# A change to a kernel

A Trainium2 kernel in Tile. Each change is traced through the code before it is run; then its result is given, and at the end why.

## The inputs

The reference program's inputs, by name, type and shape:

~~~text
L0_attn_x: float32 [16, 256, 128]
L0_attn_ln_g: float32 [128]
L0_attn_ln_b: float32 [128]
L0_attn_w_qkv: float32 [1024, 128]
L0_attn_w_out: float32 [128, 512]
L0_ffn_router_w: float32 [128, 8]
L0_ffn_router_b: float32 [8]
L0_ffn_sw1: float32 [128, 256]
L0_ffn_sb1: float32 [256]
L0_ffn_sw2: float32 [256, 128]
L0_ffn_sb2: float32 [128]
L0_ffn_rw1: float32 [8, 128, 256]
L0_ffn_rb1: float32 [8, 256]
L0_ffn_rw2: float32 [8, 256, 128]
L0_ffn_rb2: float32 [8, 128]
L1_attn_ln_w: float32 [128]
L1_attn_ln_b: float32 [128]
L1_attn_uv_w: float32 [640, 128]
L1_attn_uv_b: float32 [640]
L1_attn_gamma: float32 [2, 128]
L1_attn_beta: float32 [2, 128]
L1_attn_w: float32 [127]
L1_attn_o_w: float32 [128, 256]
L1_attn_o_b: float32 [128]
L1_ffn_gate_w: float32 [32, 128]
L1_ffn_gate_bias: float32 [32]
L1_ffn_expert_gate: float32 [32, 64, 128]
L1_ffn_expert_up: float32 [32, 64, 128]
L1_ffn_expert_down: float32 [32, 128, 64]
L1_ffn_shared_gate: float32 [128, 128]
L1_ffn_shared_up: float32 [128, 128]
L1_ffn_shared_down: float32 [128, 128]
~~~

## The kernel

This version passes the check below. Parts that the changes do not touch are left out, as marked.

~~~python
import math
from contextlib import ExitStack
import numpy as np
import concourse.bass as bass
import concourse.tile as tile
from concourse import mybir
from concourse.masks import make_identity
from concourse._compat import with_exitstack
F32 = mybir.dt.float32
I32 = mybir.dt.int32
U32 = mybir.dt.uint32
AF = mybir.ActivationFunctionType
ALU = mybir.AluOpType
AX = mybir.AxisListType
PSUM = bass.MemoryType.PSUM
P = 128
B, N, D = 16, 256, 128
T = B * N
G = 512
NG = T // G
NC = G // P
HEADS, DH = 8, 64
E0, H0 = 8, 256
E1, I1 = 32, 64
NGRP = 4
GE = E1 // NGRP
RT = 256
NT0 = 2 * T // RT + E0 - 1
W0 = 2 * H0 + 2
EPS = 1e-5
NEG = -3.4028234663852886e38
TAKEN = -(2.0 ** 127)
ROUTED = 2.5
VEC = {}
# ... lines 35 to 37 left out
NVEC = sum(k for _, k in VEC.values())
@with_exitstack
def two_layers(ctx: ExitStack, tc: tile.TileContext, a: dict, out: bass.AP):
    nc = tc.nc
    x_d = a["x"]
    const = ctx.enter_context(tc.tile_pool(name="const", bufs=1))
    keep = ctx.enter_context(tc.tile_pool(name="keep", bufs=NG))
    small = ctx.enter_context(tc.tile_pool(name="small", bufs=4))
    ps = ctx.enter_context(tc.tile_pool(name="ps", bufs=1, space=PSUM))
    rows = ctx.enter_context(tc.tile_pool(name="rows", bufs=2, space=bass.MemoryType.DRAM))
    banks = {"s": 2, "t": 2, "o": 1, "mm": 3}
    turn = [["mm"], 0]
    def bank(tag, name):
        return ps.tile([P, G], F32, tag=tag, name=name, bufs=banks[tag])
    def mm_tile(name):
        tags, n = turn
        turn[1] += 1
        return bank(tags[n % len(tags)], name)
    def acc_tile(name):
        return bank("t", name)
    def load(name, shape, src=None, eng=None, pool=const):
        t = pool.tile(shape, F32, tag=name, name=name)
        (eng or nc.scalar).dma_start(out=t, in_=a[name] if src is None else src)
        return t
    xs = []
    for g in range(NG):
        xg = const.tile([P, NC, D], F32, tag=f"x{g}", name=f"x{g}")
        xs.append(xg)
    x_r = x_d.rearrange("(g c p) d -> g p c d", p=P, c=NC)
    nc.sync.dma_start(out=xs[0], in_=x_r[0])
    vec = load("vec", [P, NVEC])
    first = ExitStack()
    w_a = first.enter_context(tc.tile_pool(name="w_a", bufs=1))
    wv = load("wv", [P, 512], pool=w_a)
    wqk = load("wqk", [P, 512], pool=w_a)
    wqks = load("wqks", [P, 512], pool=w_a)
    cosq = load("cosq", [P, N], pool=w_a, eng=nc.sync)
    sinq = load("sinq", [P, N], pool=w_a, eng=nc.sync)
    cosk = load("cosk", [P, N], pool=w_a, eng=nc.sync)
    sink = load("sink", [P, N], pool=w_a, eng=nc.sync)
    mask = load("mask", [P, 2, N], pool=w_a, eng=nc.sync)
    wo = load("wo", [P, 4, D], pool=w_a)
    rtw = load("rtw", [P, E0])
    rtb = load("rtb", [P, NC, E0], src=a["rtb"].partition_broadcast(P))
    tie0 = load("tie0", [P, E0 * E0], src=a["tie0"].partition_broadcast(P))
    for g in range(1, NG):
        nc.sync.dma_start(out=xs[g], in_=x_r[g])
    upper = load("upper", [P, P])
    steps = load("steps", [P, T // RT], src=a["steps"].partition_broadcast(P))
    tiles = load("tiles", [P, NT0], src=a["tiles"].partition_broadcast(P))
    sw1 = load("sw1", [P, H0])
    sw2 = load("sw2", [P, 2, D])
    rb2 = load("rb2", [E0, D])
    gtw = load("gtw", [P, E1])
    gtb = load("gtb", [P, NC, E1], src=a["gtb"].partition_broadcast(P))
    tieg = load("tieg", [P, NGRP * NGRP], src=a["tieg"].partition_broadcast(P))
    def col(name, i=0):
        at = VEC[name][0] + i
        return vec[:, at : at + 1]
    ident = const.tile([P, P], F32, tag="ident", name="ident")
    make_identity(nc, ident)
    mhalf = const.tile([P, NC], F32, tag="mhalf", name="mhalf")
    nc.gpsimd.memset(mhalf, -0.5)
    ones = const.tile([P, P], F32, tag="ones", name="ones")
    nc.gpsimd.memset(ones, 1.0)
    xn_all = w_a.tile([P, NG * NC, D], F32, tag="xn_all", name="xn_all")
    rk_all = const.tile([P, NG * NC, E0], F32, tag="rk_all", name="rk_all")
    pr_all = const.tile([P, NG * NC, E0], F32, tag="pr_all", name="pr_all")
    w0_all = const.tile([P, NG * NC, E0], F32, tag="w0_all", name="w0_all")
    slot_w = const.tile([P, 2, NG * NC], F32, tag="slot_w", name="slot_w")
    slot_at = const.tile([P, 2, NG * NC], U32, tag="slot_at", name="slot_at")
    tile_off = const.tile([P, NT0], I32, tag="tile_off", name="tile_off")
    x_rows = rows.tile([NT0 * RT, D], F32, tag="x_rows", name="x_rows", bufs=1)
    y_rows = rows.tile([NT0 * RT, D], F32, tag="y_rows", name="y_rows", bufs=1)
    def normalise(dst, src, name):
        st = small.tile([P, NC, 6], F32, tag="bst", name=f"bst_{name}")
        mv = small.tile([P, NC, 2], F32, tag="bmv", name=f"bmv_{name}")
        for c in range(NC):
            nc.vector.bn_stats(out=st[:, c, :], in_=src[:, c, :])
        for c in range(NC):
            nc.vector.bn_aggr(out=mv[:, c, :], in_=st[:, c, :])
        ve = small.tile([P, NC], F32, tag="bve", name=f"bve_{name}")
        nc.vector.tensor_scalar(ve, mv[:, :, 1], EPS, None, ALU.add)
        rs = small.tile([P, NC], F32, tag="brs", name=f"brs_{name}")
        nc.gpsimd.tensor_tensor(rs, ve, mhalf, ALU.pow)
        for c in range(NC):
            nc.vector.tensor_scalar(
                dst[:, c, :], src[:, c, :], mv[:, c, 0:1], rs[:, c : c + 1], ALU.subtract, ALU.mult
            )
        return mv[:, :, 1], rs
    def normalise_again(dst, src, var, rs, name):
        ve = small.tile([P, NC], F32, tag="bve2", name=f"bve2_{name}")
        nc.vector.tensor_tensor(ve, rs, rs, ALU.mult)
        nc.vector.tensor_tensor(ve, ve, var, ALU.mult)
        nc.vector.tensor_scalar(ve, ve, EPS, None, ALU.add)
        r2 = small.tile([P, NC], F32, tag="brs2", name=f"brs2_{name}")
        nc.gpsimd.tensor_tensor(r2, ve, mhalf, ALU.pow)
        for c in range(NC):
            nc.vector.tensor_scalar(dst[:, c, :], src[:, c, :], r2[:, c : c + 1], None, ALU.mult)
    def transposed(src, name):
        t = mm_tile(name)
        for c in range(NC):
            nc.tensor.transpose(t[:, c * P : (c + 1) * P], src[:, c, :], ident)
        return t
    def weights_transposed(w, n, pool, name):
        t = mm_tile(f"{name}_ps")
        for c in range(NC):
            nc.tensor.transpose(t[:n, c * P : (c + 1) * P], w[:, c, :], ident)
        s = pool.tile([n, G], F32, tag=name, name=name)
        nc.vector.tensor_copy(s, t[:n, :])
        return s
    def stored(wT, n, name):
        d = rows.tile([n, G], F32, tag=f"rows{n}", name=f"rows_{name}")
        nc.sync.dma_start(out=d, in_=wT)
        return d
    def before(rank, v, tie, n, name):
        v_o = v.unsqueeze(2).to_broadcast([P, NC, n, n])
        v_i = v.unsqueeze(3).to_broadcast([P, NC, n, n])
        gt = small.tile([P, NC, n, n], F32, tag=f"gt{n}", name=f"gt_{name}")
        eq = small.tile([P, NC, n, n], F32, tag=f"eq{n}", name=f"eq_{name}")
        nc.vector.tensor_tensor(gt, v_o, v_i, ALU.is_gt)
        nc.vector.tensor_tensor(eq, v_o, v_i, ALU.is_equal)
        nc.vector.tensor_tensor(
            eq.rearrange("p c i j -> p c (i j)"),
            eq.rearrange("p c i j -> p c (i j)"),
            tie.unsqueeze(1).to_broadcast([P, NC, n * n]),
            ALU.mult,
        )
        nc.vector.tensor_tensor(gt, gt, eq, ALU.add)
        nc.vector.tensor_reduce(rank, gt, AX.X, ALU.add)
    def route0(g, xnT):
        ps_r = mm_tile(f"rt_{g}")
        ps_r = ps_r[:, : NC * E0].rearrange("p (c e) -> p c e", e=E0)
        for c in range(NC):
            nc.tensor.matmul(ps_r[:, c, :], xnT[:, c * P : (c + 1) * P], rtw, start=True, stop=True)
        lg = small.tile([P, NC, E0], F32, tag="lg", name=f"lg_{g}")
        nc.vector.tensor_tensor(lg, ps_r, rtb, ALU.add)
        mx = small.tile([P, NC], F32, tag="rmx", name=f"rmx_{g}")
        nc.vector.tensor_reduce(mx, lg, AX.X, ALU.max)
        nc.vector.tensor_tensor(lg, lg, mx.unsqueeze(2).to_broadcast([P, NC, E0]), ALU.subtract)
        pr = pr_all[:, g * NC : (g + 1) * NC, :]
        nc.scalar.activation(pr, lg, AF.Exp)
        sm = small.tile([P, NC], F32, tag="rsm", name=f"rsm_{g}")
        nc.vector.tensor_reduce(sm, pr, AX.X, ALU.add)
        nc.vector.reciprocal(sm, sm)
        nc.vector.tensor_tensor(pr, pr, sm.unsqueeze(2).to_broadcast([P, NC, E0]), ALU.mult)
        before(rk_all[:, g * NC : (g + 1) * NC, :], pr, tie0, E0, f"r0_{g}")
    scattered = []
    def places0(wk):
        nch = NG * NC
        fl = lambda t: t.rearrange("p n e -> p (n e)")
        top, sel = (wk.tile([P, nch, E0], F32, tag=f"m{i}", name=f"m{i}", bufs=1) for i in range(2))
        nc.vector.tensor_scalar(fl(sel), fl(rk_all), 2.0, None, ALU.is_lt)
        nc.vector.tensor_scalar(fl(top), fl(rk_all), 0.0, None, ALU.is_equal)
        nc.vector.tensor_tensor(fl(w0_all), fl(sel), fl(pr_all), ALU.mult)
        acc = sel
        for i in range(5):
            k = 1 << i
            nxt = wk.tile([P, nch, E0], F32, tag=f"cum{i % 2}", name=f"cum{i}", bufs=1)
            nc.vector.tensor_copy(nxt[:, :k, :], acc[:, :k, :])
            nc.vector.tensor_tensor(nxt[:, k:, :], acc[:, k:, :], acc[:, : nch - k, :], ALU.add)
            acc = nxt
        ex = wk.tile([P, nch, E0], F32, tag="ex", name="ex", bufs=1)
        nc.vector.tensor_tensor(ex, acc, sel, ALU.subtract)
        pos_ps = mm_tile("pos_ps")[:, : nch * E0]
        nc.tensor.matmul(pos_ps, upper, fl(sel), start=True, stop=False)
        nc.tensor.matmul(pos_ps, ones, fl(ex), start=False, stop=True)
        cnt = mm_tile("cnt_ps")[:, :E0]
        nc.tensor.matmul(cnt, ones, acc[:, nch - 1, :], start=True, stop=True)
        ns = T // RT
        full = wk.tile([P, E0, ns], F32, tag="full", name="full", bufs=1)
        nc.vector.tensor_tensor(
            full, cnt.unsqueeze(2).to_broadcast([P, E0, ns]), steps.unsqueeze(1).to_broadcast([P, E0, ns]), ALU.is_gt
        )
        used = wk.tile([P, E0], F32, tag="used", name="used", bufs=1)
        nc.vector.tensor_reduce(used, full, AX.X, ALU.add)
        low = wk.tile([P, E0, E0], F32, tag="low", name="low", bufs=1)
        nc.vector.tensor_tensor(
            low, used.unsqueeze(1).to_broadcast([P, E0, E0]), tie0.rearrange("p (i j) -> p i j", j=E0), ALU.mult
        )
        begin = wk.tile([P, E0], F32, tag="begin", name="begin", bufs=1)
        nc.vector.tensor_reduce(begin, low, AX.X, ALU.add)
        row0 = wk.tile([P, E0], F32, tag="row0", name="row0", bufs=1)
        nc.vector.tensor_scalar(row0, begin, float(RT), None, ALU.mult)
        pos = wk.tile([P, nch, E0], F32, tag="pos", name="pos", bufs=1)
        nc.vector.tensor_tensor(
            pos, pos_ps.rearrange("p (n e) -> p n e", e=E0), row0.unsqueeze(1).to_broadcast([P, nch, E0]), ALU.add
        )
        nc.vector.tensor_tensor(fl(sel), fl(sel), fl(top), ALU.subtract)
        for s, m in enumerate((top, sel)):
            at = wk.tile([P, nch, E0], F32, tag="at", name=f"at{s}", bufs=1)
            nc.vector.tensor_tensor(at, m, pos, ALU.mult)
            atr = wk.tile([P, nch], F32, tag="atr", name=f"atr{s}", bufs=1)
            nc.vector.tensor_reduce(atr, at, AX.X, ALU.add)
            nc.vector.tensor_copy(slot_at[:, s, :], atr)
        for s, m in enumerate((top, sel)):
            nc.vector.tensor_tensor(m, m, pr_all, ALU.mult)
            nc.vector.tensor_reduce(slot_w[:, s, :], m, AX.X, ALU.add)
        le = wk.tile([P, NT0, E0], F32, tag="le", name="le", bufs=1)
        nc.vector.tensor_tensor(
            le, begin.unsqueeze(1).to_broadcast([P, NT0, E0]), tiles.unsqueeze(2).to_broadcast([P, NT0, E0]), ALU.is_le
        )
        ex_t = wk.tile([P, NT0], F32, tag="ex_t", name="ex_t", bufs=1)
        nc.vector.tensor_reduce(ex_t, le, AX.X, ALU.add)
        nc.vector.tensor_scalar(ex_t, ex_t, -1.0, None, ALU.add)
        off = wk.tile([P, NT0], F32, tag="off", name="off", bufs=1)
        nc.vector.tensor_scalar(off, ex_t, float(P), None, ALU.mult)
        nc.vector.tensor_copy(tile_off, off)
    def scatter0(chunks, behind):
        with tc.issue_after(behind.ins):
            for n in chunks:
                for s in range(2):
                    ins = nc.gpsimd.indirect_dma_start(
                        out=x_rows, out_offset=bass.IndirectOffsetOnAxis(ap=slot_at[:, s, n : n + 1], axis=0),
                        in_=xn_all[:, n, :], in_offset=None, bounds_check=NT0 * RT - 1, oob_is_err=True,
                    )
                    if scattered:
                        tc.declare_no_dep(ins.ins, group="places", reason="no two of them write the same row")
                    tc.add_to_no_dep_group("places", ins.ins)
                    scattered.append(ins)
    yTs, xnTs, again = [], [], {}
    with first as pa:
        wk = pa.enter_context(tc.tile_pool(name="wkA", bufs=2))
        gate = [None]
        def routed(g):
            with tc.issue_after(gate[0].ins) if gate[0] is not None else ExitStack():
                xn = xn_all[:, g * NC : (g + 1) * NC, :]
                again[g] = normalise(xn, xs[g], f"a{g}")
            t = transposed(xn, f"xnT_{g}")
            xnT = keep.tile([P, G], F32, tag="xnT", name=f"xnTs_{g}")
            nc.scalar.copy(xnT, t)
            route0(g, xnT)
            xnTs.append(xnT)
        xhTs0, vs, oTs, heads = {}, {}, {}, {}
        def prepare(g):
            xh = wk.tile([P, NC, D], F32, tag="xh", name=f"xh_{g}", bufs=1)
            normalise_again(xh, xn_all[:, g * NC : (g + 1) * NC, :], *again[g], f"b{g}")
            t = transposed(xh, f"xhT_{g}")
            xhT = wk.tile([P, G], F32, tag="xhT", name=f"xhTs_{g}")
            nc.scalar.activation(xhT, t, AF.Identity, bias=col("ln_b"), scale=col("ln_g"))
            xhTs0[g] = xhT
            vs[g] = wk.tile([P, NC, 512], F32, tag="v", name=f"v_{g}")
        def values(g, c):
            pv = mm_tile(f"pv_{g}_{c}")
            nc.tensor.matmul(pv, xhTs0[g][:, c * P : (c + 1) * P], wv, start=True, stop=True)
            nc.scalar.copy(vs[g][:, c, :], pv)
        def over(t):
            return t.unsqueeze(1).to_broadcast([P, 2, N])
        last_add = [None]
        def rotated(n):
            g, hp = divmod(n, 4)
            h = slice(hp * P, (hp + 1) * P)
            pq = mm_tile(f"pq_{g}_{hp}")
            nc.tensor.matmul(pq, wqk[:, h], xhTs0[g], start=True, stop=True)
            pw = mm_tile(f"pw_{g}_{hp}")
            nc.tensor.matmul(pw, wqks[:, h], xhTs0[g], start=True, stop=True)
            got = []
            for what, cs, sn in (("q", cosq, sinq), ("k", cosk, sink)):
                r = wk.tile([P, 2, N], F32, tag=f"rot{what}", name=f"{what}_{g}_{hp}", bufs=3)
                s = wk.tile([P, 2, N], F32, tag="rots", name=f"s{what}_{g}_{hp}", bufs=3)
                nc.vector.tensor_tensor(r, pq.rearrange("p (b n) -> p b n", n=N), over(cs), ALU.mult)
                nc.vector.tensor_tensor(s, pw.rearrange("p (b n) -> p b n", n=N), over(sn), ALU.mult)
                last_add[0] = nc.gpsimd.tensor_tensor(r, r, s, ALU.add)
                got.append(r)
            heads[n] = got
        def scores(s):
            q, k = heads[s // 2]
            b = s % 2
            pr = wk.tile([P, 2, 2, N], F32, tag="pr", name=f"p_{s}", bufs=4)
            mx = small.tile([P, 4], F32, tag="amx", name=f"mx_{s}")
            nm = small.tile([P, 4], F32, tag="anm", name=f"nm_{s}")
            sm = small.tile([P, 4], F32, tag="asm", name=f"sm_{s}")
            sp = [bank("s", f"s_{s}_{h}").rearrange("p (i j) -> p i j", j=N) for h in range(2)]
            for i in range(2):
                for h in range(2):
                    rows = slice(h * DH, (h + 1) * DH)
                    nc.tensor.matmul(
                        sp[h][:, i, :], q[rows, b, i * P : (i + 1) * P], k[rows, b, :], start=True, stop=True
                    )
            for h in range(2):
                for i in range(2):
                    nc.vector.tensor_tensor_reduce(
                        out=pr[:, h, i, :], in0=sp[h][:, i, :], in1=mask[:, i, :], scale=1.0, scalar=NEG,
                        op0=ALU.add, op1=ALU.max, accum_out=mx[:, 2 * h + i : 2 * h + i + 1],
                    )
                gate[0] = nc.vector.tensor_scalar(nm[:, 2 * h : 2 * h + 2], mx[:, 2 * h : 2 * h + 2], -1.0, None, ALU.mult)
            for h in range(2):
                for i in range(2):
                    row = pr[:, h, i, :]
                    n = 2 * h + i
                    nc.scalar.activation(
                        row, row, AF.Exp, bias=nm[:, n : n + 1], scale=1.0, accum_out=sm[:, n : n + 1]
                    )
            nc.vector.reciprocal(sm, sm)
            for h in range(2):
                for i in range(2):
                    row = pr[:, h, i, :]
                    nc.vector.tensor_scalar(row, row, sm[:, 2 * h + i : 2 * h + i + 1], None, ALU.mult)
            return pr
        def turned0(s, pr):
            pT = wk.tile([P, 2, 2, N], F32, tag="pT", name=f"pT_{s}")
            for h in range(2):
                tp = bank("t", f"t_{s}_{h}")
                for j in range(2):
                    for i in range(2):
                        at = j * N + i * P
                        nc.tensor.transpose(tp[:, at : at + P], pr[:, h, i, j * P : (j + 1) * P], ident)
                nc.scalar.copy(pT[:, h].rearrange("p j i -> p (j i)"), tp)
            return pT
        def attended(s, pT):
            g, (hp, b) = s // 8, divmod(s % 8, 2)
            if s % 8 == 0:
                oTs[g] = wk.tile([P, 4, G], F32, tag="oT", name=f"oT_{g}")
            op = bank("o", f"o_{s}")[:, :N]
            for j in range(2):
                for h in range(2):
                    nc.tensor.matmul(
                        op[h * DH : (h + 1) * DH, :],
                        vs[g][:, 2 * b + j, (2 * hp + h) * DH : (2 * hp + h + 1) * DH],
                        pT[:, h, j, :], start=(j == 0), stop=(j == 1),
                    )
            nc.scalar.copy(oTs[g][:, hp, b * N : (b + 1) * N], op)
        def project(g):
            oT = oTs.pop(g)
            yp = mm_tile(f"y0_{g}")
            for hp in range(4):
                nc.tensor.matmul(yp, wo[:, hp, :], oT[:, hp, :], start=(hp == 0), stop=(hp == 3))
            yT = keep.tile([P, G], F32, tag="yT", name=f"yT_{g}")
            nc.scalar.activation(yT, yp, AF.Identity, bias=col("sb2"))
            yTs.append(yT)
        NS = NG * 8
        state = {}
        with tc.manual_schedule(engines={mybir.EngineType.PE}):
            routed(0)
            prepare(0)
            rotated(0)
            for c in range(NC):
                values(0, c)
            for s in range(-2, NS):
                g, r = divmod(s, 8)
                if s >= 0:
                    pT = turned0(s, state.pop(s))
                if s + 2 < NS:
                    state[s + 2] = scores(s + 2)
                if s >= 0:
                    attended(s, pT)
                if s % 2 == 0 and s // 2 + 2 < NS // 2:
                    rotated(s // 2 + 2)
                if s < 0:
                    continue
                if r == 0 and g > 0:
                    project(g - 1)
                if r in (1, 4) and len(xnTs) < NG:
                    routed(len(xnTs))
                if r == 2 and g + 1 < NG:
                    prepare(g + 1)
                if r in (3, 5, 6, 7) and g + 1 < NG:
                    values(g + 1, (3, 5, 6, 7).index(r))
                if s == 8:
                    zero = w_a.tile([P, 2 * D], F32, tag="zero", name="zero")
                    with tc.issue_after(last_add[0].ins):
                        nc.gpsimd.memset(zero, 0.0)
                    x_r0 = x_rows.rearrange("(t p c) d -> p t (c d)", p=P, c=2)
                    nc.sync.dma_start(out=x_r0, in_=zero.unsqueeze(1).to_broadcast([P, NT0, 2 * D]))
                if s == 33:
                    places0(wk)
                if 40 <= s < 56 and s % 2 == 0:
                    at = 2 * (s - 40)
                    scatter0(range(at, at + 4), last_add[0])
            project(NG - 1)
    turn[0] = ["mm", "s", "mm", "o", "mm", "s"]
    late = ctx.enter_context(tc.tile_pool(name="late", bufs=1))
    spread = ctx.enter_context(tc.tile_pool(name="spread", bufs=4))
# ... lines 411 to 413 left out
    uvs = load("uvs", [P, P], pool=late, eng=nc.sync)
    vb = load("vb", [P, 256], src=a["vb"].partition_broadcast(P), pool=late, eng=nc.sync)
    cosr = load("cosr", [P, N], pool=late, eng=nc.sync)
    sinr = load("sinr", [P, N], pool=late, eng=nc.sync)
# ... lines 418 to 422 left out
    with ExitStack() as pb:
        wk = pb.enter_context(tc.tile_pool(name="wkB", bufs=2))
        def shared0(g):
            wT = weights_transposed(w0_all[:, g * NC : (g + 1) * NC], E0, wk, "wT0")
            yp = acc_tile(f"y1_{g}")
            nc.tensor.matmul(yp, rb2, wT, start=True, stop=False)
            for c in range(2):
                hp = mm_tile(f"hs_{g}_{c}")
                nc.tensor.matmul(hp, sw1[:, c * P : (c + 1) * P], xnTs[g], start=True, stop=True)
                h = wk.tile([P, G], F32, tag="hs", name=f"hss_{g}_{c}", bufs=4)
                nc.scalar.activation(h, hp, AF.Gelu, bias=col("sb1", c))
                nc.tensor.matmul(yp, sw2[:, c, :], h, start=False, stop=(c == 1))
            nc.vector.tensor_tensor(yTs[g], yTs[g], yp, ALU.add)
        xr = x_rows.rearrange("(t c p) d -> t p c d", p=P, c=2)
        yr = y_rows.rearrange("(t c p) d -> t p c d", p=P, c=2)
        offs = {}
        def fetched(t):
            if t % 8 == 0:
                n = min(8, NT0 - t)
                got = nc.values_load_multi_w_load_instructions(
                    tile_off[0:1, t : t + n], engines=[mybir.EngineType.SP], min_val=0, max_val=(E0 - 1) * P,
                    skip_runtime_bounds_check_because="a count of comparisons, from 0 to 7, times 128",
                )[1]
                for i in range(n):
                    offs[t + i] = got[i]
            we = wk.tile([P, W0], F32, tag="we", name=f"we_{t}", bufs=6)
            nc.sync.dma_start(out=we, in_=a["ex0"][bass.ds(offs[t], P), :])
            xt = wk.tile([P, 2, D], F32, tag="xt", name=f"xt_{t}", bufs=6)
            ins = nc.sync.dma_start(out=xt, in_=xr[t])
            for sc in scattered:
                tc.add_manual_dep(
# ... lines 454 to 457 left out
        def turned(t, we, xt):
            tp = mm_tile(f"xtT_{t}")[:, :RT]
            for c in range(2):
                nc.tensor.transpose(tp[:, c * P : (c + 1) * P], xt[:, c, :], ident)
            xT = wk.tile([P, RT], F32, tag="xT", name=f"xT_{t}", bufs=4)
            nc.vector.tensor_copy(xT, tp)
            return we, xT
        def hidden(t, we, xT):
            hp = mm_tile(f"h0_{t}").rearrange("p (c t) -> p c t", t=RT)
            h = wk.tile([P, 2, RT], F32, tag="h", name=f"h0s_{t}", bufs=4)
            for c in range(2):
                nc.tensor.matmul(hp[:, c, :], we[:, c * P : (c + 1) * P], xT, start=True, stop=True)
            for c in range(2):
                at = 2 * H0 + c
                nc.scalar.activation(h[:, c, :], hp[:, c, :], AF.Gelu, bias=we[:, at : at + 1])
            return we, h
        def down(t, we, h):
            yp = mm_tile(f"yr_{t}")[:, : 2 * D].rearrange("p (c d) -> p c d", d=D)
            for ch in range(2):
                for c in range(2):
                    nc.tensor.matmul(
                        yp[:, ch, :], h[:, c, ch * P : (ch + 1) * P], we[:, H0 + c * D : H0 + (c + 1) * D],
                        start=(c == 0), stop=(c == 1),
                    )
            y = wk.tile([P, 2, D], F32, tag="yt", name=f"yt_{t}", bufs=4)
            nc.vector.tensor_copy(y, yp)
            nc.sync.dma_start(out=yr[t], in_=y)
        for g in range(NG):
            shared0(g)
        stage = [fetched, turned, hidden, down]
        at = [0, 4, 5, 6]
        state = {}
        for t in range(NT0 + at[-1]):
            for f, d in zip(stage, at):
                i = t - d
                if 0 <= i < NT0:
                    state[i] = f(i, *state.get(i, ()))
        eg = load("eg", [P, E1 // 2, P], pool=late, eng=nc.sync)
        eu = load("eu", [P, E1 // 2, P], pool=late, eng=nc.sync)
        ed = load("ed", [P, E1 // 2, D], pool=late, eng=nc.sync)
    with ExitStack() as pc:
        wk = pc.enter_context(tc.tile_pool(name="wkC", bufs=2))
        xn1Ts, xhTs, scs = {}, {}, {}
        def finish0(g):
            yg = wk.tile([P, NC * 2, D], F32, tag="yg", name=f"yg_{g}", bufs=1)
            for c in range(NC):
                for s in range(2):
                    nc.gpsimd.indirect_dma_start(
                        out=yg[:, 2 * c + s, :], out_offset=None, in_=y_rows,
                        in_offset=bass.IndirectOffsetOnAxis(
                            ap=slot_at[:, s, g * NC + c : g * NC + c + 1], axis=0
                        ),
                        bounds_check=NT0 * RT - 1, oob_is_err=True,
                    )
            yield
            t = transposed(yTs[g].rearrange("p (c t) -> p c t", t=P), f"yt_{g}")
            nc.vector.tensor_tensor(xs[g], xs[g], t.rearrange("p (c d) -> p c d", d=D), ALU.add)
            for c in range(NC):
                for s in range(2):
                    nc.vector.scalar_tensor_tensor(
                        xs[g][:, c, :], yg[:, 2 * c + s, :], slot_w[:, s, g * NC + c : g * NC + c + 1],
                        xs[g][:, c, :], ALU.mult, ALU.add,
                    )
            yield
            xn = wk.tile([P, NC, D], F32, tag="xn", name=f"xn1_{g}")
            again = normalise(xn, xs[g], f"c{g}")
            nc.gpsimd.tensor_tensor(xs[g], xs[g], xn, ALU.add)
            t = transposed(xn, f"xn1T_{g}")
            xnT = wk.tile([P, G], F32, tag="xn1T", name=f"xn1Ts_{g}")
            nc.scalar.copy(xnT, t)
            xn1Ts[g] = xnT
            yield
            xh = wk.tile([P, NC, D], F32, tag="xh", name=f"xh1_{g}")
            normalise_again(xh, xn, *again, f"d{g}")
            t = transposed(xh, f"xh1T_{g}")
            xhT = wk.tile([P, G], F32, tag="xh1T", name=f"xh1Ts_{g}")
            nc.scalar.activation(xhT, t, AF.Identity, bias=col("ln_b1"), scale=col("ln_w1"))
            xhTs[g] = xhT
            yield
            gl = mm_tile(f"gl_{g}")
            for c in range(NC):
                nc.tensor.matmul(
                    gl[:, c * E1 : (c + 1) * E1], xnT[:, c * P : (c + 1) * P], gtw, start=True, stop=True
                )
            sc = wk.tile([P, NC, E1], F32, tag="sc", name=f"sc_{g}")
            nc.scalar.activation(sc.rearrange("p c e -> p (c e)"), gl[:, : NC * E1], AF.Sigmoid)
            scs[g] = sc
            yield
        def route1(g):
            sc = scs[g]
            ch = small.tile([P, NC, E1], F32, tag="ch", name=f"ch_{g}")
            nc.vector.tensor_tensor(ch, sc, gtb, ALU.add)
            t8 = small.tile([P, NC * NGRP, 8], F32, tag="t8", name=f"t8_{g}")
            chg = ch.rearrange("p c (q e) -> p (c q) e", e=GE)
            for n in range(NC * NGRP):
                nc.vector.max(out=t8[:, n, :], in_=chg[:, n, :])
            gs = small.tile([P, NC, NGRP], F32, tag="gsum", name=f"gs_{g}")
            nc.vector.tensor_tensor(gs.rearrange("p c q -> p (c q)"), t8[:, :, 0], t8[:, :, 1], ALU.add)
            rk = small.tile([P, NC, NGRP], F32, tag="grk", name=f"grk_{g}")
            before(rk, gs, tieg, NGRP, f"r1_{g}")
            nc.vector.tensor_scalar(rk, rk, 2.0, None, ALU.is_lt)
            nc.vector.tensor_tensor(
                chg, chg, rk.rearrange("p c q -> p (c q)").unsqueeze(2).to_broadcast([P, NC * NGRP, GE]), ALU.mult
            )
            nc.vector.tensor_scalar(ch, ch, 0.0, None, ALU.add)
            m8 = small.tile([P, NC, 8], F32, tag="m8", name=f"m8_{g}")
            rp = small.tile([P, NC, E1], F32, tag="rp", name=f"rp_{g}")
# ... lines 565 to 570 left out
            w = small.tile([P, NC, E1], F32, tag="w1", name=f"w1_{g}")
            nc.vector.scalar_tensor_tensor(w, rp, TAKEN, sc, ALU.is_equal, ALU.mult)
            sm = small.tile([P, NC], F32, tag="wsm", name=f"wsm_{g}")
# ... lines 574 to 581 left out
            for q in range(E1 // 4):
                bc = spread.tile([P, 2, G], F32, tag="bc", name=f"bc1_{g}_{q}")
# ... lines 584 to 590 left out
        def gau(g, zp):
            xhT = xhTs[g]
            u = wk.tile([P, 2, G], F32, tag="u", name=f"u_{g}", bufs=1)
            base = []
            for what, w, b in (("b", uvb, col("bb")), ("s", uvs, col("bsb"))):
                pb_ = mm_tile(f"pb{what}_{g}")
                nc.tensor.matmul(pb_, w, xhT, start=True, stop=True)
                t = wk.tile([P, G], F32, tag=f"base{what}", name=f"base{what}_{g}", bufs=1)
                nc.scalar.activation(t, pb_, AF.Silu, bias=b)
                base.append(t)
            v = wk.tile([P, NC, 256], F32, tag="v1", name=f"v1_{g}")
# ... lines 602 to 614 left out
            for n in range(2):
                r = wk.tile([P, 2, N], F32, tag=f"r1{n}", name=f"r1{n}_{g}")
                s = wk.tile([P, 2, N], F32, tag="r1s", name=f"r1s{n}_{g}")
# ... lines 618 to 625 left out
            gated = wk.tile([P, 2, G], F32, tag="gated", name=f"gated_{g}")
            yield
            kerns = []
            for b in range(2):
# ... lines 630 to 634 left out
                kn = wk.tile([P, 2, N], F32, tag="kn", name=f"kn_{g}_{b}")
# ... lines 636 to 656 left out
        def finish1(g, zp):
            z = wk.tile([P, G], F32, tag="z", name=f"z_{g}", bufs=1)
            nc.scalar.activation(z, zp, AF.Identity, bias=col("ob"))
            t = transposed(z.rearrange("p (c t) -> p c t", t=P), f"zt_{g}")
            o = wk.tile([P, NC, D], F32, tag="o", name=f"out_{g}")
            nc.vector.tensor_tensor(o, xs[g], t.rearrange("p (c d) -> p c d", d=D), ALU.add)
            nc.sync.dma_start(out=out.rearrange("(g c p) d -> g p c d", p=P, c=NC)[g], in_=o)
        last = None
        for _ in finish0(0):
            pass
        wT = None
        for g in range(NG):
# ... lines 669 to 678 left out
            for n in range(-1, E1 // 2):
# ... lines 680 to 684 left out
                h = wk.tile([P, G], F32, tag="h1", name=f"h1_{g}_{n}", bufs=4)
# ... lines 686 to 706 left out
def _tables():
# ... lines 708 to 713 left out
    scale = sbase[None, :] ** ((t[:, None] - 192.0) / 64.0)
    def rows(m):
        return np.ascontiguousarray(np.tile(m.T, (4, 1)).astype(f))
# ... lines 717 to 727 left out
    c["cosr"] = np.tile(np.cos(ang).T, (2, 1)).astype(f)
# ... lines 729 to 734 left out
def _laid_out(v):
# ... lines 736 to 743 left out
    d["rtb"] = np.tile(v["L0_ffn_router_b"], (NC, 1))
# ... lines 745 to 751 left out
    def swap(m):
        return np.concatenate([m[64:], m[:64]])
# ... lines 754 to 762 left out
    d["gtb"] = np.tile(v["L1_ffn_gate_bias"], (NC, 1))
    for n, src in (("eg", "expert_gate"), ("eu", "expert_up")):
# ... lines 765 to 768 left out
    ga, be = v["L1_attn_gamma"], v["L1_attn_beta"]
# ... lines 770 to 778 left out
def kernel(**inputs):
# ... lines 780 to 784 left out
    for name, m in arrays.items():
        given[f"in_{name}_dram"] = m
        args[name] = nc.dram_tensor(f"in_{name}_dram", m.shape, mybir.dt.from_np(m.dtype), kind="ExternalInput").ap()
    got = nc.dram_tensor("out_0_dram", (T, D), F32, kind="ExternalOutput").ap()
# ... lines 789 to 793 left out
~~~

## The check

Each version is built for the chip and then run in the instruction-level simulator with its race detector on. The run must end, and the outputs must be finite and agree with the reference within bounds. A version can fail by a data race, a semaphore race, a deadlock, NaN or inf, wrong values, a read of memory that it has not written, or a refusal by the build. The simulator fills memory that was never written with NaN and refuses most reads of bytes that still belong to an earlier tile. Tile gives a tile its slot at its first write; tiles of one tag take their slots in the order in which the code first writes them, while other ready work may be reordered; a deadlock over slots is found when the kernel is built.

## Change 1, to the kernel above

~~~diff
--- before.py
+++ after.py
@@ -101,6 +101,7 @@
     ones = const.tile([P, P], F32, tag="ones", name="ones")
     nc.gpsimd.memset(ones, 1.0)
     xn_all = w_a.tile([P, NG * NC, D], F32, tag="xn_all", name="xn_all")
+    r2_all = const.tile([P, NG, NC], F32, tag="r2_all", name="r2_all")
     rk_all = const.tile([P, NG * NC, E0], F32, tag="rk_all", name="rk_all")
     pr_all = const.tile([P, NG * NC, E0], F32, tag="pr_all", name="pr_all")
     w0_all = const.tile([P, NG * NC, E0], F32, tag="w0_all", name="w0_all")
@@ -125,13 +126,13 @@
                 dst[:, c, :], src[:, c, :], mv[:, c, 0:1], rs[:, c : c + 1], ALU.subtract, ALU.mult
             )
         return mv[:, :, 1], rs
-    def normalise_again(dst, src, var, rs, name):
+    def again(r2, var, rs, name):
         ve = small.tile([P, NC], F32, tag="bve2", name=f"bve2_{name}")
         nc.vector.tensor_tensor(ve, rs, rs, ALU.mult)
         nc.vector.tensor_tensor(ve, ve, var, ALU.mult)
         nc.vector.tensor_scalar(ve, ve, EPS, None, ALU.add)
-        r2 = small.tile([P, NC], F32, tag="brs2", name=f"brs2_{name}")
         nc.gpsimd.tensor_tensor(r2, ve, mhalf, ALU.pow)
+    def scaled(dst, src, r2):
         for c in range(NC):
             nc.vector.tensor_scalar(dst[:, c, :], src[:, c, :], r2[:, c : c + 1], None, ALU.mult)
     def transposed(src, name):
@@ -153,8 +154,8 @@
     def before(rank, v, tie, n, name):
         v_o = v.unsqueeze(2).to_broadcast([P, NC, n, n])
         v_i = v.unsqueeze(3).to_broadcast([P, NC, n, n])
-        gt = small.tile([P, NC, n, n], F32, tag=f"gt{n}", name=f"gt_{name}")
-        eq = small.tile([P, NC, n, n], F32, tag=f"eq{n}", name=f"eq_{name}")
+        gt = small.tile([P, NC, n, n], F32, tag=f"gt{n}", name=f"gt_{name}", bufs=2)
+        eq = small.tile([P, NC, n, n], F32, tag=f"eq{n}", name=f"eq_{name}", bufs=2)
         nc.vector.tensor_tensor(gt, v_o, v_i, ALU.is_gt)
         nc.vector.tensor_tensor(eq, v_o, v_i, ALU.is_equal)
         nc.vector.tensor_tensor(
@@ -170,6 +171,7 @@
         ps_r = ps_r[:, : NC * E0].rearrange("p (c e) -> p c e", e=E0)
         for c in range(NC):
             nc.tensor.matmul(ps_r[:, c, :], xnT[:, c * P : (c + 1) * P], rtw, start=True, stop=True)
+        yield
         lg = small.tile([P, NC, E0], F32, tag="lg", name=f"lg_{g}")
         nc.vector.tensor_tensor(lg, ps_r, rtb, ALU.add)
         mx = small.tile([P, NC], F32, tag="rmx", name=f"rmx_{g}")
@@ -177,11 +179,13 @@
         nc.vector.tensor_tensor(lg, lg, mx.unsqueeze(2).to_broadcast([P, NC, E0]), ALU.subtract)
         pr = pr_all[:, g * NC : (g + 1) * NC, :]
         nc.scalar.activation(pr, lg, AF.Exp)
+        yield
         sm = small.tile([P, NC], F32, tag="rsm", name=f"rsm_{g}")
         nc.vector.tensor_reduce(sm, pr, AX.X, ALU.add)
         nc.vector.reciprocal(sm, sm)
         nc.vector.tensor_tensor(pr, pr, sm.unsqueeze(2).to_broadcast([P, NC, E0]), ALU.mult)
         before(rk_all[:, g * NC : (g + 1) * NC, :], pr, tie0, E0, f"r0_{g}")
+        yield
     scattered = []
     def places0(wk):
         nch = NG * NC
@@ -243,47 +247,47 @@
         off = wk.tile([P, NT0], F32, tag="off", name="off", bufs=1)
         nc.vector.tensor_scalar(off, ex_t, float(P), None, ALU.mult)
         nc.vector.tensor_copy(tile_off, off)
-    def scatter0(chunks, behind):
-        with tc.issue_after(behind.ins):
-            for n in chunks:
-                for s in range(2):
-                    ins = nc.gpsimd.indirect_dma_start(
-                        out=x_rows, out_offset=bass.IndirectOffsetOnAxis(ap=slot_at[:, s, n : n + 1], axis=0),
-                        in_=xn_all[:, n, :], in_offset=None, bounds_check=NT0 * RT - 1, oob_is_err=True,
-                    )
-                    if scattered:
-                        tc.declare_no_dep(ins.ins, group="places", reason="no two of them write the same row")
-                    tc.add_to_no_dep_group("places", ins.ins)
-                    scattered.append(ins)
-    yTs, xnTs, again = [], [], {}
+    def scatter0(n):
+        for s in range(2):
+            ins = nc.gpsimd.indirect_dma_start(
+                out=x_rows, out_offset=bass.IndirectOffsetOnAxis(ap=slot_at[:, s, n : n + 1], axis=0),
+                in_=xn_all[:, n, :], in_offset=None, bounds_check=NT0 * RT - 1, oob_is_err=True,
+            )
+            if scattered:
+                tc.declare_no_dep(ins.ins, group="places", reason="no two of them write the same row")
+            tc.add_to_no_dep_group("places", ins.ins)
+            scattered.append(ins)
+    yTs, xnTs = [], []
     with first as pa:
         wk = pa.enter_context(tc.tile_pool(name="wkA", bufs=2))
-        gate = [None]
         def routed(g):
-            with tc.issue_after(gate[0].ins) if gate[0] is not None else ExitStack():
-                xn = xn_all[:, g * NC : (g + 1) * NC, :]
-                again[g] = normalise(xn, xs[g], f"a{g}")
+            xn = xn_all[:, g * NC : (g + 1) * NC, :]
+            again(r2_all[:, g, :], *normalise(xn, xs[g], f"a{g}"), f"b{g}")
+            yield
             t = transposed(xn, f"xnT_{g}")
             xnT = keep.tile([P, G], F32, tag="xnT", name=f"xnTs_{g}")
             nc.scalar.copy(xnT, t)
-            route0(g, xnT)
             xnTs.append(xnT)
+            yield
+            yield from route0(g, xnT)
         xhTs0, vs, oTs, heads = {}, {}, {}, {}
         def prepare(g):
-            xh = wk.tile([P, NC, D], F32, tag="xh", name=f"xh_{g}", bufs=1)
-            normalise_again(xh, xn_all[:, g * NC : (g + 1) * NC, :], *again[g], f"b{g}")
+            xh = wk.tile([P, NC, D], F32, tag="xh", name=f"xh_{g}")
+            scaled(xh, xn_all[:, g * NC : (g + 1) * NC, :], r2_all[:, g, :])
+            yield
             t = transposed(xh, f"xhT_{g}")
             xhT = wk.tile([P, G], F32, tag="xhT", name=f"xhTs_{g}")
             nc.scalar.activation(xhT, t, AF.Identity, bias=col("ln_b"), scale=col("ln_g"))
             xhTs0[g] = xhT
             vs[g] = wk.tile([P, NC, 512], F32, tag="v", name=f"v_{g}")
+            yield
         def values(g, c):
             pv = mm_tile(f"pv_{g}_{c}")
             nc.tensor.matmul(pv, xhTs0[g][:, c * P : (c + 1) * P], wv, start=True, stop=True)
-            nc.scalar.copy(vs[g][:, c, :], pv)
+            later.append(lambda: nc.scalar.copy(vs[g][:, c, :], pv))
         def over(t):
             return t.unsqueeze(1).to_broadcast([P, 2, N])
-        last_add = [None]
+        later, turning = [], []
         def rotated(n):
             g, hp = divmod(n, 4)
             h = slice(hp * P, (hp + 1) * P)
@@ -291,22 +295,21 @@
             nc.tensor.matmul(pq, wqk[:, h], xhTs0[g], start=True, stop=True)
             pw = mm_tile(f"pw_{g}_{hp}")
             nc.tensor.matmul(pw, wqks[:, h], xhTs0[g], start=True, stop=True)
-            got = []
-            for what, cs, sn in (("q", cosq, sinq), ("k", cosk, sink)):
+            heads[n] = got = []
+            def half(what, cs, sn):
                 r = wk.tile([P, 2, N], F32, tag=f"rot{what}", name=f"{what}_{g}_{hp}", bufs=3)
                 s = wk.tile([P, 2, N], F32, tag="rots", name=f"s{what}_{g}_{hp}", bufs=3)
                 nc.vector.tensor_tensor(r, pq.rearrange("p (b n) -> p b n", n=N), over(cs), ALU.mult)
                 nc.vector.tensor_tensor(s, pw.rearrange("p (b n) -> p b n", n=N), over(sn), ALU.mult)
-                last_add[0] = nc.gpsimd.tensor_tensor(r, r, s, ALU.add)
+                nc.gpsimd.tensor_tensor(r, r, s, ALU.add)
                 got.append(r)
-            heads[n] = got
+            turning.extend((lambda: half("q", cosq, sinq), lambda: half("k", cosk, sink)))
         def scores(s):
             q, k = heads[s // 2]
             b = s % 2
-            pr = wk.tile([P, 2, 2, N], F32, tag="pr", name=f"p_{s}", bufs=4)
+            pr = wk.tile([P, 2, 2, N], F32, tag="pr", name=f"p_{s}", bufs=3)
             mx = small.tile([P, 4], F32, tag="amx", name=f"mx_{s}")
             nm = small.tile([P, 4], F32, tag="anm", name=f"nm_{s}")
-            sm = small.tile([P, 4], F32, tag="asm", name=f"sm_{s}")
             sp = [bank("s", f"s_{s}_{h}").rearrange("p (i j) -> p i j", j=N) for h in range(2)]
             for i in range(2):
                 for h in range(2):
@@ -320,29 +323,35 @@
                         out=pr[:, h, i, :], in0=sp[h][:, i, :], in1=mask[:, i, :], scale=1.0, scalar=NEG,
                         op0=ALU.add, op1=ALU.max, accum_out=mx[:, 2 * h + i : 2 * h + i + 1],
                     )
-                gate[0] = nc.vector.tensor_scalar(nm[:, 2 * h : 2 * h + 2], mx[:, 2 * h : 2 * h + 2], -1.0, None, ALU.mult)
-            for h in range(2):
-                for i in range(2):
-                    row = pr[:, h, i, :]
-                    n = 2 * h + i
-                    nc.scalar.activation(
-                        row, row, AF.Exp, bias=nm[:, n : n + 1], scale=1.0, accum_out=sm[:, n : n + 1]
-                    )
+                nc.vector.tensor_scalar(nm[:, 2 * h : 2 * h + 2], mx[:, 2 * h : 2 * h + 2], -1.0, None, ALU.mult)
+            return pr, nm
+        def exponentials(s, pr, nm):
+            sm = small.tile([P, 4], F32, tag="asm", name=f"sm_{s}")
+            for n in range(4):
+                row = pr[:, n // 2, n % 2, :]
+                nc.scalar.activation(
+                    row, row, AF.Exp, bias=nm[:, n : n + 1], scale=1.0, accum_out=sm[:, n : n + 1]
+                )
+            return sm
+        def divided(s, pr, sm):
             nc.vector.reciprocal(sm, sm)
-            for h in range(2):
-                for i in range(2):
-                    row = pr[:, h, i, :]
-                    nc.vector.tensor_scalar(row, row, sm[:, 2 * h + i : 2 * h + i + 1], None, ALU.mult)
-            return pr
+            for n in range(4):
+                row = pr[:, n // 2, n % 2, :]
+                nc.vector.tensor_scalar(row, row, sm[:, n : n + 1], None, ALU.mult)
         def turned0(s, pr):
-            pT = wk.tile([P, 2, 2, N], F32, tag="pT", name=f"pT_{s}")
+            tps = []
             for h in range(2):
                 tp = bank("t", f"t_{s}_{h}")
                 for j in range(2):
                     for i in range(2):
                         at = j * N + i * P
                         nc.tensor.transpose(tp[:, at : at + P], pr[:, h, i, j * P : (j + 1) * P], ident)
-                nc.scalar.copy(pT[:, h].rearrange("p j i -> p (j i)"), tp)
+                tps.append(tp)
+            return tps
+        def evicted(s, tps):
+            pT = wk.tile([P, 2, 2, N], F32, tag="pT", name=f"pT_{s}")
+            for h in range(2):
+                nc.scalar.copy(pT[:, h].rearrange("p j i -> p (j i)"), tps[h])
             return pT
         def attended(s, pT):
             g, (hp, b) = s // 8, divmod(s % 8, 2)
@@ -366,44 +375,77 @@
             nc.scalar.activation(yT, yp, AF.Identity, bias=col("sb2"))
             yTs.append(yT)
         NS = NG * 8
-        state = {}
-        with tc.manual_schedule(engines={mybir.EngineType.PE}):
-            routed(0)
-            prepare(0)
+        sc, pTs, sms = {}, {}, {}
+        order = mybir.EngineType
+        with tc.manual_schedule(engines={order.PE, order.DVE, order.Activation, order.Pool}):
+            routing = {g: routed(g) for g in range(NG)}
+            preparing = {g: prepare(g) for g in range(NG)}
+            def step(gens, g, n=1):
+                if 0 <= g < NG:
+                    for _ in range(n):
+                        next(gens[g], None)
+            step(routing, 0)
+            step(preparing, 0, 2)
             rotated(0)
+            for f in turning:
+                f()
+            turning.clear()
+            step(routing, 0, 2)
+            step(routing, 1)
+            step(preparing, 1)
             for c in range(NC):
                 values(0, c)
-            for s in range(-2, NS):
+            for f in later:
+                f()
+            later.clear()
+            step(routing, 0, 2)
+            step(routing, 1)
+            rotated(1)
+            for s in range(-2, NS + 1):
                 g, r = divmod(s, 8)
-                if s >= 0:
-                    pT = turned0(s, state.pop(s))
+                if 0 <= s < NS:
+                    tps = turned0(s, sc.pop(s)[0])
+                if 0 <= s + 1 < NS:
+                    sms[s + 1] = exponentials(s + 1, *sc[s + 1])
+                if 0 <= s < NS:
+                    pTs[s] = evicted(s, tps)
+                for f in later:
+                    f()
+                later.clear()
+                if turning:
+                    turning.pop(0)()
                 if s + 2 < NS:
-                    state[s + 2] = scores(s + 2)
-                if s >= 0:
-                    attended(s, pT)
-                if s % 2 == 0 and s // 2 + 2 < NS // 2:
-                    rotated(s // 2 + 2)
+                    sc[s + 2] = scores(s + 2)
+                if s >= 1:
+                    attended(s - 1, pTs.pop(s - 1))
+                if turning:
+                    turning.pop(0)()
+                if 0 <= s + 1 < NS:
+                    divided(s + 1, sc[s + 1][0], sms.pop(s + 1))
+                if s % 2 and 2 <= (s + 5) // 2 < NS // 2:
+                    rotated((s + 5) // 2)
                 if s < 0:
+                    step(routing, 1, 2)
                     continue
-                if r == 0 and g > 0:
+                if r == 0:
+                    step(preparing, g + 1)
+                if r == 2 and g:
                     project(g - 1)
-                if r in (1, 4) and len(xnTs) < NG:
-                    routed(len(xnTs))
-                if r == 2 and g + 1 < NG:
-                    prepare(g + 1)
-                if r in (3, 5, 6, 7) and g + 1 < NG:
-                    values(g + 1, (3, 5, 6, 7).index(r))
-                if s == 8:
+                if r in (4, 6) and g + 1 < NG:
+                    values(g + 1, r - 4)
+                    values(g + 1, r - 3)
+                if r == 6:
+                    step(preparing, g + 2)
+                step(routing, 2 * g + 2 + r // 4, (1, 1, 1, 2)[r % 4])
+                if s == 10:
                     zero = w_a.tile([P, 2 * D], F32, tag="zero", name="zero")
-                    with tc.issue_after(last_add[0].ins):
-                        nc.gpsimd.memset(zero, 0.0)
+                    nc.gpsimd.memset(zero, 0.0)
                     x_r0 = x_rows.rearrange("(t p c) d -> p t (c d)", p=P, c=2)
                     nc.sync.dma_start(out=x_r0, in_=zero.unsqueeze(1).to_broadcast([P, NT0, 2 * D]))
-                if s == 33:
+                if s == 26:
                     places0(wk)
-                if 40 <= s < 56 and s % 2 == 0:
-                    at = 2 * (s - 40)
-                    scatter0(range(at, at + 4), last_add[0])
+                if 27 <= s < 59:
+                    scatter0(s - 27)
             project(NG - 1)
     turn[0] = ["mm", "s", "mm", "o", "mm", "s"]
     late = ctx.enter_context(tc.tile_pool(name="late", bufs=1))
@@ -520,7 +562,8 @@
                     )
             yield
             xn = wk.tile([P, NC, D], F32, tag="xn", name=f"xn1_{g}")
-            again = normalise(xn, xs[g], f"c{g}")
+            r2 = small.tile([P, NC], F32, tag="brs2", name=f"brs2_{g}")
+            again(r2, *normalise(xn, xs[g], f"c{g}"), f"d{g}")
             nc.gpsimd.tensor_tensor(xs[g], xs[g], xn, ALU.add)
             t = transposed(xn, f"xn1T_{g}")
             xnT = wk.tile([P, G], F32, tag="xn1T", name=f"xn1Ts_{g}")
@@ -528,7 +571,7 @@
             xn1Ts[g] = xnT
             yield
             xh = wk.tile([P, NC, D], F32, tag="xh", name=f"xh1_{g}")
-            normalise_again(xh, xn, *again, f"d{g}")
+            scaled(xh, xn, r2)
             t = transposed(xh, f"xh1T_{g}")
             xhT = wk.tile([P, G], F32, tag="xh1T", name=f"xh1Ts_{g}")
             nc.scalar.activation(xhT, t, AF.Identity, bias=col("ln_b1"), scale=col("ln_w1"))
~~~

### Trace

1. The hunks, in order.
 - `r2_all` is added to `const`: [P, 8, 4] F32, 128 bytes a partition.
 - `normalise_again` splits into `again(r2, ...)` and `scaled(...)`.
 - `before`: tags gt/eq go from 4 to 2 bufs.
 - `route0`, `routed` and `prepare` become generators.
 - `scatter0(n)` takes one chunk, with no `issue_after`. `gate` and `last_add` go.
 - tag `xh` goes from 1 to 2 bufs. `values` defers its copy to `later`, and `rotated` defers its halves to `turning`.
 - `scores` splits into `scores`, `exponentials` and `divided`, and `pr` goes from 4 to 3 bufs. `turned0` splits off `evicted`.
 - The loop runs to NS inclusive, and four engines are in manual order.
 - zero fill at s=10, `places0` at 26, scatters at 27..58.
 - `finish0` uses `again` and `scaled` with a `brs2` tile.

2. Generator stages. NG=8, NC=4, NS=64. `routed` has five stages: normalise plus r2; transposes plus `xnT`; router matmuls; `lg` and Exp; sum and `before`.
 - Group 0: 1+2+2 = 5.
 - Group 1: one, one, then 2 at s=-2 and 2 at s=-1, six calls. The sixth returns None through `next(gens[g], None)`.
 - Groups 2..7: `2 * g + 2 + r // 4` with counts 1,1,1,2 gives group 2 at s=0..3, group 3 at s=4..7, group 7 at s=20..23. At s=24 the index is 8 and is skipped.
 
 `places0` at s=26 reads `rk_all` and `pr_all`, complete at s=23. `xnTs` is appended in the order 0..7.

3. `r2_all` is new; who writes it before `scaled` reads it? `prepare(0)` and `prepare(1)` stage 1 follow routing stage 1 of their groups in the prologue. `prepare(2)` stage 1 is at s=6, routing(2) stage 1 at s=0. `prepare(7)` is at s=46, routing(7) at s=20. The Pool pow writes the same slice `r2_all[:, g, :]`. Pool takes SBUF operands only here, and the DVE reads a [P,1] column as scalar, a legal form. In `finish0`, `r2` is written before the yield and read after it, from a tag with 4 slots.

4. Heads. `rotated(n)` is issued at s=2n-5, and its halves pop at s=2n-4. `scores(2n)` runs at s=2n-2.
 - First: `rotated(1)` in the prologue, both halves at s=-2, `scores(2)` at s=0.
 - Middle: n=4 at s=3, halves at 4, scores at 6.
 - Last: s=57 gives n=31, halves at 58, `scores(62)` at 60.
 
 `heads[n] = got = []` is filled in the order q, k. `rotq` has 3 slots: tile n at s=2n-4 replaces n-3, last read by `scores` at s=2n-7. `rots` tiles are each read by the Pool add in the same half.

5. Softmax pipeline. s=-2: `scores(0)`. s=-1: `exponentials(0)`, `scores(1)`, `divided(0)`. s=0: `turned0(0)` pops `sc[0]`, then `exponentials(1)`, `evicted(0)`, `scores(2)`, `divided(1)`. s=64: `attended(63)` only, then `project(7)`. Are three `pr` slots enough? `scores(s+2)` writes the tile that replaces `p_{s-1}`, last read by `turned0(s-1)` one trip earlier. `pT` with 2: `pT_s` replaces `pT_{s-2}`, read by `attended(s-2)` at trip s-1. Banks "t": `t_s` needs `evicted(s-1)`. Bank "o": the previous copy comes earlier in program order. Each of these holds.

6. Group buffers.
 - `xhT_{g+1}` is written at s=8g. It replaces `xhT_{g-1}`, last read by `rotated(4g-1)` at s=8g-7. `rotated(4g+4)` at s=8g+3 reads the new one.
 - `v_{g+1}` is first written by the deferred copy at s=8g+5; `v_{g-1}` was last read by `attended(8g-1)` at s=8g. Its last copy is at 8g+7, and the first read at 8g+9.
 - `oT_{g+1}` is first written at 8g+9; `oT_{g-1}` is read by `project` at 8g+2.
 - `xh_{g+2}` is written at 8g+6, and `xh_g` was transposed at 8(g-1).

7. The three "mm" banks, now with deferred readers: can a first write wait on a reader behind it? In the loop:
 - r=2: `project` (read at once), then `rt` held. r=3: `pq`, `pw` make three, and `rt` is read at the end of that trip.
 - r=4: halves free two, then pv0, pv1. r=5: copies free both, then `pq`, `pw`, `xnT`.
 - r=6: pv2, pv3, `rt`. r=7: copies free two, `pq`, `pw`, then `rt` is read.
 - r=0: halves free both, `xhT`.
 
 No fourth tile is ever live. s=26 adds `pos_ps` and `cnt_ps` with nothing else held.

8. The prologue does exceed three: `rt_0`, pv0, pv1, pv2, pv3 are written before the copies and before `lg`. On PE, pv2 waits for `rt_0` or pv0 to be released. `rt_0` is released by the `lg` add on DVE; before it DVE has the halves and `normalise`, `again` and `scaled` of groups 0 and 1, none of which needs pv2. The pv0 copy on ACT follows `xnT_0`'s copy and needs only pv0. pv3 then waits for a further copy, also free to run. The group 0 Exp stands behind the copies on ACT, and nothing those copies need depends on it. The chain is PE to DVE/ACT with no edge back, so no cycle.

9. Pool in fixed order. Its pow results feed the DVE, and its adds wait for DVE halves ahead of them. Scatters at s=27..58 (32 chunks, n=0..31) wait for `slot_at` from `places0` and for the zero DMA of s=10, whose memset is ahead on Pool. Neither waits on a later Pool instruction. The Trainium skill says DMAs are ordered only by a completion semaphore; the zero fill stays outside group "places", so each scatter keeps its dependency on it. The scatters remain in `scattered` for the dependencies of `fetched` (partly left out).

10. PSUM bank use from DVE, ACT and PE: the skill wants accesses to one bank and quadrant by different engines ordered. Every deferred reader still uses the tile object, so its dependency is traced. The start flags of the matmul groups are unchanged.

11. Names and space. `again` was a dict and a local of `finish0`; both are replaced, and the function is the only binding printed. Lambdas capture call-local `g`, `c`, `pv`, `pq`, `pw`, so late binding does no harm. Space: +128, +2048 for `xh`, -4096 for `pr`, -4096 and -1024 for gt/eq, so the total falls.

12. Weighing. No fault was found. The riskiest new access is the pv2/pv3 write in the prologue before its slot's readers are issued; it is closed by the pv0 and pv1 copies of `for f in later: f()` on ACT and the `lg` add on DVE, none of which depends on it. What remains is how the builder treats four manual engines and the unprinted lines. The forecast is a pass.

Verdict before the run: it passes the check (chance of passing: 85 in 100).

### Result

The version passed the check. It also gave the right result on a Trainium2 chip.

## Why change 1 passed

A near version deadlocked:

~~~text
DeadlockException: Deadlock detected!
Tile cnt_ps_2340 (needed by I-2341, InstMatmult from kernel.py::210) is waiting for a slot of tag 'mm' of pool 'ps' (bufs=3); all of that tag's slots are held by pos_ps_2337, pq_4_1_2311, pw_4_1_2313.
If the tiles on a line above must be live at the same time, raise bufs= for their tag or give some of them another tag.
  line 832, in kernel: with tile.TileContext(nc) as tc:
~~~

From that version to this one:

~~~diff
--- before.py
+++ after.py
@@ -443,8 +443,8 @@
                     x_r0 = x_rows.rearrange("(t p c) d -> p t (c d)", p=P, c=2)
                     nc.sync.dma_start(out=x_r0, in_=zero.unsqueeze(1).to_broadcast([P, NT0, 2 * D]))
-                if s == 29:
+                if s == 26:
                     places0(wk)
-                if 30 <= s < 62:
-                    scatter0(s - 30)
+                if 27 <= s < 59:
+                    scatter0(s - 27)
             project(NG - 1)
     turn[0] = ["mm", "s", "mm", "o", "mm", "s"]
~~~

The tightest place is `places0`, which takes two of the three "mm" banks at once: `pos_ps` is read only in `pos`, after `full` has used `cnt`. So at most one other "mm" tile may be held when it is called. `rotated` now leaves `pq` and `pw` unread: it is called at odd s, and its halves pop from `turning` in the next trip.

In the near version `if s == 29:` follows `rotated((s + 5) // 2)` in the same trip. That is `rotated(17)`, hence `pq_4_1` and `pw_4_1`. Their halves would be issued at s=30, behind `places0` in the fixed DVE order. With `pos_ps` all three slots are full. `cnt_ps` waits for one, while the DVE reads that would free them stand behind `full`, which needs `cnt_ps`. The message names exactly those three holders.

`if s == 26:` is an even trip. The halves of `rotated(15)`, called at s=25, are both popped earlier in trip 26, `project(2)` has its bank read at once, and no `values` or routing tile is held. Two banks suffice. The original kernel called `places0` at the odd s=33; there only PE was in manual order, and its `rotated` issued the readers at once.

The rule comes from the message and the code: when all of a tag's slots are held, a fixed engine order must not put every reader that would release one behind an instruction that needs the tile waiting for a slot.

The trace in hindsight. The forecast was right. Step 7 decided it: it followed the three banks trip by trip and found that s=26 "adds `pos_ps` and `cnt_ps` with nothing else held", which the recount confirms. Step 12 ranked the prologue's pv2 and pv3 writes as riskiest; the near version's run points to `places0` as the place that broke. The pass settles the doubt of step 12 about four manually ordered engines in this build, and step 8's claim that the prologue has no cycle. Step 9 leaned on a builder behaviour not printed, that each scatter keeps its dependency on the zero fill outside group "places"; the pass agrees with it. Step 9 also left the dependencies in `fetched` to lines partly left out.

To carry over. When PSUM readers are deferred to a later trip under a fixed engine order, count the held tiles of the tag at every one-off call in the loop, with its trip's parity, and check that the releasing readers do not stand, in their engine's fixed order, behind an instruction that needs the one waiting for the slot.
